# A change to a kernel

A Trainium2 kernel in Tile for eight cores. Each change is traced through the code before it is run; then its result is given, and at the end why.

## The inputs

From the reference program:

~~~python
kernel_name = 'mk_sandwich_d1_jaxref_r4_1c79d3'
~~~

The reference program's inputs, by name, type and shape, before any split over the cores:

~~~text
L0_attn_hidden_states: bfloat16 [4, 1024, 256]
L0_attn_Wq: bfloat16 [256, 256]
L0_attn_Wk: bfloat16 [256, 256]
L0_attn_fc1_w: bfloat16 [16, 1]
L0_attn_fc1_b: bfloat16 [16]
L0_attn_fc2_w: bfloat16 [256, 16]
L0_attn_fc2_b: bfloat16 [256]
L0_ffn_gate_w: bfloat16 [256, 8]
L0_ffn_gate_b: bfloat16 [8]
L0_ffn_w1: bfloat16 [8, 256, 1024]
L0_ffn_b1: bfloat16 [8, 1024]
L0_ffn_w2: bfloat16 [8, 1024, 256]
L0_ffn_b2: bfloat16 [8, 256]
~~~

## The kernel

This version passes the check below.

~~~python
import numpy as np
import ml_dtypes
import concourse.bass as bass
from concourse import mybir
from concourse.libnrt import (
    TRN2_NUM_CORES_PER_NODE,
    PhysicalAddress,
    get_dma_mask_from_physical,
    logical_to_physical_core_id,
)
from concourse.kernels.custom_comms.operand import DstId, remote_transfer
F32 = mybir.dt.float32
F16 = mybir.dt.float16
I32 = mybir.dt.int32
BF = mybir.dt.bfloat16
U32 = mybir.dt.uint32
AF = mybir.ActivationFunctionType
OP = mybir.AluOpType
EPS = 1e-5
NEG = -1e30
def input_shard_spec():
    return {"L0_attn_hidden_states": (("core_a", "core_b"), None, None)}
def _plan(node):
    phys = [logical_to_physical_core_id(lg, node, trn_type="TRN2") for lg in range(TRN2_NUM_CORES_PER_NODE)]
    plan = {}
    for lg, ps in enumerate(phys):
        chip = phys[lg - lg % 8 : lg - lg % 8 + 8]
        masks = [get_dma_mask_from_physical(p, chip[0]) for p in chip]
        plan[ps] = (lg % 8, chip[0], masks[lg % 8], sum(bin(m).count("1") for m in masks))
    return plan
def _tables():
    d = 256
    inv = (np.float32(32.0) ** (-np.arange(0, d, 2, dtype=np.float32) / np.float32(d))).astype(np.float32)
    pos = np.arange(1024, dtype=np.float32)
    ang = (inv[:, None] * pos[None, :]).astype(np.float32)
    return (
        np.cos(ang).astype(ml_dtypes.bfloat16),
        np.sin(ang).astype(ml_dtypes.bfloat16),
    )
def _consts():
    cos, sin = _tables()
    qi, oi, ki = np.meshgrid(np.arange(128), np.arange(2), np.arange(128), indexing="ij")
    order = np.arange(1024).reshape(4, 128, 2).transpose(0, 2, 1)
    rope = np.stack([t.astype(np.float32)[:, order] for t in (cos, sin)], axis=1)
    dyn = np.zeros((2, 128, 1280), np.float32)
    for c in range(2):
        dyn[c, :, 0:256] = np.where(2 * ki + oi <= 2 * qi + c, 0.0, NEG).reshape(128, 256)
        dyn[c, :, 256:1280] = rope[:, :, :, c].reshape(128, 1024)
    rope = np.ascontiguousarray(rope.reshape(128, 2048)).astype(ml_dtypes.bfloat16)
    dyn = dyn.astype(ml_dtypes.bfloat16)
    mats = np.zeros((128, 384), np.float32)
    mats[:, 0:128] = np.eye(128)
    mats[:, 128:256] = np.triu(np.ones((128, 128)), 1)
    mats[:, 256:384] = 1.0
    mats = mats.astype(ml_dtypes.bfloat16)
    iota = np.broadcast_to(np.arange(1, 513, dtype=np.float16)[None], (128, 512))
    io = np.zeros((128, 16), np.float32)
    io[:, 0:8] = np.arange(8)[None]
    io[:, 8:16] = np.arange(128)[:, None] + 128 * np.arange(8)[None]
    raw = np.concatenate([np.ascontiguousarray(iota).view(np.int16), io.view(np.int16)], axis=1)
    return dyn, rope, mats, np.ascontiguousarray(raw).view(ml_dtypes.bfloat16)
def kernel(tc, ins, outs):
    nc = tc.nc
    x = ins["L0_attn_hidden_states"]
    out = outs[0]
    wq, wk = ins["L0_attn_Wq"], ins["L0_attn_Wk"]
    fc1w, fc1b = ins["L0_attn_fc1_w"], ins["L0_attn_fc1_b"]
    fc2w, fc2b = ins["L0_attn_fc2_w"], ins["L0_attn_fc2_b"]
    gw, gb = ins["L0_ffn_gate_w"], ins["L0_ffn_gate_b"]
    w1, b1, w2, b2 = ins["L0_ffn_w1"], ins["L0_ffn_b1"], ins["L0_ffn_w2"], ins["L0_ffn_b2"]
    ET = mybir.EngineType
    dyn_np, rope_np, mats_np, raw_np = _consts()
    dyn_d = nc.inline_tensor(dyn_np, name="c_dyn")
    rope_d = nc.inline_tensor(rope_np, name="c_rope")
    mats_d = nc.inline_tensor(mats_np, name="c_mats")
    raw_d = nc.inline_tensor(raw_np, name="c_raw")
    import contextlib
    with contextlib.ExitStack() as es:
        P = es.enter_context(tc.sbuf_pool(name="pers", bufs=1))
        att = contextlib.ExitStack()
        W = att.enter_context(tc.sbuf_pool(name="work", bufs=2))
        def st(shape, dt, name):
            return P.tile(shape, dt, name=name)
        xa = [W.tile([128, 2, 2, 256], BF, name=f"x{h}", bufs=1) for h in range(2)]
        xv = x[0].rearrange("(i p o) d -> p i o d", o=2, p=128)
        for h in range(2):
            nc.sync.dma_start(out=xa[h][:], in_=xv[:, 2 * h : 2 * h + 2])
        def xtile(j):
            return xa[j // 4][:, (j % 4) // 2, j % 2]
        c = nc.sync.snap(nc.sync.partition_id() % 2)
        xo = st([128, 4, 256], BF, "xo")
        cst = st([128, 384], BF, "cst")
        nc.scalar.dma_start(out=cst[:], in_=mats_d[:, :])
        ident, UT, ONE = cst[:, 0:128], cst[:, 128:256], cst[:, 256:384]
        wqk = st([128, 2, 2, 256], BF, "wqk")
        nc.scalar.dma_start(out=wqk[:, 0], in_=wk[:, :].rearrange("(h p) d -> p h d", p=128))
        nc.scalar.dma_start(out=wqk[:, 1], in_=wq[:, :].rearrange("(h p) d -> p h d", p=128))
        cst2 = W.tile([128, 2048], BF, name="cst2", bufs=1)
        cs = cst2[:].rearrange("p (k j q) -> p k j q", k=2, q=128)
        rope_v = rope_d[:, :].rearrange("p (k j q) -> p k j q", k=2, q=128)
        nc.sync.dma_start(out=cs[:, :, 0:4], in_=rope_v[:, :, 0:4])
        dyn = st([128, 1280], BF, "dyn")
        nc.sync.dma_start(out=dyn[:], in_=dyn_d[:, :, :][bass.ds(c, 1)][0])
        nc.sync.dma_start(out=cs[:, :, 4:8], in_=rope_v[:, :, 4:8])
        maskt = dyn[:, 0:256]
        csq = dyn[:, 256:1280].rearrange("p (k i q) -> p k i q", k=2, q=128)
        nc.sync.dma_start(
            out=xo[:], in_=x[0].rearrange("(i p o) d -> o p i d", o=2, p=128)[bass.ds(c, 1)][0]
        )
        fw = st([128, 2, 113], BF, "fw")
        nc.gpsimd.memset(fw[:], 0.0)
        fws = st([128, 2, 17], BF, "fws")
        nc.gpsimd.dma_start(out=fws[:, :, 0:16], in_=fc2w[:, :].rearrange("(h p) k -> p h k", p=128))
        nc.gpsimd.dma_start(out=fws[:, :, 16:17], in_=fc2b[:].rearrange("(h p k) -> p h k", p=128, k=1))
        gwt = st([128, 2, 8], BF, "gwt")
        nc.gpsimd.dma_start(out=gwt[:], in_=gw[:, :].rearrange("(h p) e -> p h e", p=128))
        f1 = st([128, 2, 16], BF, "f1")
        nc.gpsimd.dma_start(out=f1[:, 0], in_=fc1w[:, :].rearrange("a b -> b a").partition_broadcast(128))
        nc.gpsimd.dma_start(out=f1[:, 1], in_=fc1b[:].partition_broadcast(128))
        gbt = st([128, 8], BF, "gbt")
        nc.gpsimd.dma_start(out=gbt[:], in_=gb[:].partition_broadcast(128))
        b1r = st([80, 128], BF, "b1r")
        nc.gpsimd.dma_start(out=b1r[0:64], in_=b1[:, :].rearrange("e (f p) -> (e f) p", p=128))
        nc.gpsimd.dma_start(out=b1r[64:80], in_=b2[:, :].rearrange("e (h p) -> (e h) p", p=128))
        w1t = [st([128, 2, 1024], BF, f"w1t{e}") for e in range(8)]
        w2t = [st([128, 8, 256], BF, f"w2t{e}") for e in range(8)]
        raw = st([128, 544], BF, "raw")
        for e in range(8):
            nc.sync.dma_start(out=w1t[e][:], in_=w1[e].rearrange("(h p) f -> p h f", p=128))
            nc.sync.dma_start(out=w2t[e][:], in_=w2[e].rearrange("(f p) d -> p f d", p=128))
            if e == 0:
                nc.sync.dma_start(out=raw[:], in_=raw_d[:, :])
        iota = raw[:, 0:512].bitcast(F16)
        iot = raw[:, 512:544].bitcast(F32)
        io8 = iot[:, 0:8]
        zz = st([128, 512], BF, "zz")
        nc.vector.memset(zz[:], 0.0)
        mhalf = st([128, 8], F32, "mhalf")
        nc.gpsimd.memset(mhalf[:], -0.5)
        H = [st([128, 113], BF, f"H{i}") for i in range(4)]
        for i in range(4):
            nc.vector.memset(H[i][:], 0.0)
            nc.vector.memset(H[i][:, 64:65], 1.0)
            nc.vector.memset(H[i][:, 112:113], 1.0)
        Fm = st([113, 264], BF, "Fm")
        nc.vector.memset(Fm[:], 0.0)
        onesf = st([128, 8], F32, "onesf")
        nc.vector.memset(onesf[:], 1.0)
        epst = st([128, 1], F32, "epst")
        nc.vector.memset(epst[:], EPS)
        every = [st([128, 8, 256], BF, f"every{i}") for i in range(4)]
        yT = st([128, 2, 1536], BF, "yT")
        yes = [st([128, 2, 512], BF, f"ye{k}") for k in range(2)]
        nc.vector.memset(yes[0][:], 0.0)
        nc.vector.memset(yes[1][:], 0.0)
        def rstd(out_ap, var_ap, n, name, pool):
            t = pool.tile([128, n], F32, name=name + "ln", bufs=4)
            nc.scalar.activation(out=t[:], in_=var_ap, func=AF.Ln, bias=epst[:, 0:1])
            nc.scalar.activation(out=out_ap, in_=t[:], func=AF.Exp, scale=-0.5)
        def junk(n, cols=512):
            for _ in range(n):
                nc.tensor.matmul(jk[:, 0:cols], zz[:, 0:128], zz[:, 0:cols], start=True, stop=True)
        xnT = [st([128, 2, 512], BF, f"xnT{g}") for g in range(2)]
        wT = [st([128, 2, 256], BF, f"wT{k}") for k in range(2)]
        kT = [st([128, 2, 512], BF, f"kT{g}") for g in range(2)]
        qT = [st([128, 2, 256], BF, f"qT{g}") for g in range(2)]
        xoT = [st([128, 2, 256], BF, f"xoT{p}") for p in range(2)]
        rawx = st([128, 4, 8], F32, "rawx")
        nG = st([128, 8], F32, "nG")
        oacc = [st([128, 1], F32, f"oacc{i}") for i in range(4)]
        x1 = [st([128, 256], F32, f"x1{i}") for i in range(4)]
        hib = st([128, 4, 256], BF, "hib")
        c2 = st([128, 4], F32, "c2")
        lg = [st([128, 8], F32, f"lg{i}") for i in range(4)]
        mx = st([128, 4, 8], F32, "mx")
        mi = st([128, 4, 8], U32, "mi")
        b1c = st([128, 80], F32, "b1c")
        b2c = b1c[:, 64:80]
        with tc.psum_pool(name="psA", bufs=2) as PS, tc.manual_schedule(
            engines={ET.PE, ET.Activation, ET.DVE, ET.Pool}
        ):
            nc.scalar.preload_act_table_set("natural_log_exp_and_others")
            cP = nc.tensor.snap(nc.tensor.partition_id() % 2)
            jk = PS.tile([128, 512], F32, name="jk", tag="sc")
            junk(8)
            def wload(k):
                pt = PS.tile([128, 2, 256], BF, name="pt", tag="tp")
                for dh in range(2):
                    for ih in range(2):
                        nc.tensor.transpose(
                            pt[:, ih, dh * 128 : (dh + 1) * 128],
                            wqk[:, k, dh, ih * 128 : (ih + 1) * 128],
                            ident,
                        )
                nc.scalar.copy(out=wT[k][:], in_=pt[:])
            mvs, rs = {}, {}
            def ln1_stats(p):
                mv = W.tile([128, 2, 2], F32, name="l1mv", bufs=4)
                s6 = W.tile([128, 2, 6], F32, name="l1s6", bufs=4)
                for t in range(2):
                    nc.vector.bn_stats(out=s6[:, t], in_=xtile(2 * p + t))
                for t in range(2):
                    nc.vector.bn_aggr(out=mv[:, t], in_=s6[:, t])
                r = W.tile([128, 2], F32, name="l1r", bufs=4)
                rstd(r[:], mv[:, :, 1], 2, "l1", W)
                mvs[p], rs[p] = mv, r
            def ln1_apply(p):
                mv, r = mvs[p], rs[p]
                pt = PS.tile([128, 2, 256], BF, name="ptx", tag="tp")
                for t in range(2):
                    xn = W.tile([128, 256], BF, name="xn", bufs=4)
                    nc.vector.tensor_scalar(
                        out=xn[:], in0=xtile(2 * p + t), scalar1=mv[:, t, 0:1], scalar2=r[:, t : t + 1],
                        op0=OP.subtract, op1=OP.mult,
                    )
                    for h in range(2):
                        nc.tensor.transpose(
                            pt[:, h, t * 128 : (t + 1) * 128], xn[:, h * 128 : (h + 1) * 128], ident
                        )
                nc.scalar.copy(out=xnT[p // 2][:, :, (p % 2) * 256 : (p % 2 + 1) * 256], in_=pt[:])
            kr, qr = {}, {}
            def kproj(g):
                kr[g] = W.tile([128, 2, 512], BF, name="kr")
                for dh in range(2):
                    pk = PS.tile([128, 512], F32, name="pk", tag="pj")
                    for ih in range(2):
                        nc.tensor.matmul(
                            pk[:], wT[0][:, ih, dh * 128 : (dh + 1) * 128], xnT[g][:, ih],
                            start=(ih == 0), stop=(ih == 1),
                        )
                    nc.scalar.copy(out=kr[g][:, dh], in_=pk[:])
            def qproj(g):
                qr[g] = W.tile([128, 2, 256], BF, name="qr")
                pk = PS.tile([128, 2, 256], F32, name="pk", tag="pj")
                for dh in range(2):
                    for ih in range(2):
                        own = xnT[g][:, ih].rearrange("p (i o q) -> p o i q", o=2, q=128)[:, bass.ds(cP, 1)][:, 0]
                        nc.tensor.matmul(
                            pk[:, dh], wT[1][:, ih, dh * 128 : (dh + 1) * 128], own,
                            start=(ih == 0), stop=(ih == 1),
                        )
                nc.scalar.copy(out=qr[g][:], in_=pk[:])
            def rope(dst, src, cosap, sinap, shape, eng=None):
                eng = eng or nc.vector
                a = W.tile([128] + shape, BF, name="ra", tag="ra%d" % len(shape))
                b = W.tile([128] + shape, BF, name="rb", tag="rb%d" % len(shape))
                eng.tensor_mul(out=a[:], in0=src, in1=cosap)
                eng.tensor_mul(out=b[:], in0=src, in1=sinap)
                eng.tensor_sub(out=dst[:, 0], in0=a[:, 0], in1=b[:, 1])
                eng.tensor_add(out=dst[:, 1], in0=a[:, 1], in1=b[:, 0])
            def krope(g):
                t = [
                    cs[:, k, 4 * g : 4 * g + 4, :].rearrange("p j q -> p (j q)").unsqueeze(1).to_broadcast([128, 2, 512])
                    for k in range(2)
                ]
                rope(kT[g][:], kr[g][:], t[0], t[1], [2, 512])
            def qrope(g, eng=None):
                t = [
                    csq[:, k, 2 * g : 2 * g + 2, :].unsqueeze(1).to_broadcast([128, 2, 2, 128])
                    for k in range(2)
                ]
                v = lambda ap: ap.rearrange("p h (i q) -> p h i q", q=128)
                rope(v(qT[g][:]), v(qr[g][:]), t[0], t[1], [2, 2, 128], eng)
            def rawT(p):
                px = PS.tile([128, 2, 256], BF, name="px", tag="pj")
                for t in range(2):
                    for h in range(2):
                        nc.tensor.transpose(
                            px[:, h, t * 128 : (t + 1) * 128], xo[:, 2 * p + t, h * 128 : (h + 1) * 128], ident
                        )
                nc.scalar.copy(out=xoT[p][:], in_=px[:])
            ln1_stats(0)
            ln1_stats(1)
            wload(0)
            junk(1)
            ln1_apply(0)
            junk(1)
            ln1_stats(2)
            ln1_apply(1)
            ln1_stats(3)
            wload(1)
            kproj(0)
            ln1_apply(2)
            qproj(0)
            ln1_apply(3)
            def score(i):
                nfull = 256 * i + 256
                ps = PS.tile([128, 1024], F32, name="ps", tag="sc")
                for b0 in range(0, nfull, 512):
                    n = min(512, nfull - b0)
                    last = b0 + n == nfull
                    for dh in range(2):
                        nc.tensor.matmul(
                            ps[:, b0 : b0 + n], qT[i // 2][:, dh, (i % 2) * 128 : (i % 2 + 1) * 128],
                            kT[b0 // 512][:, dh, 0:n], start=(dh == 0), stop=(dh == 1),
                        )
                        if last and dh == 0:
                            nc.tensor.matmul(
                                ps[:, 256 * i : 256 * i + 256], ident, maskt, start=False, stop=False,
                                skip_group_check=True,
                            )
                ex = W.tile([128, 1024], BF, name="ex")
                nc.scalar.activation(
                    out=ex[:, :nfull], in_=ps[:, :nfull], func=AF.Exp, scale=1.0 / 16, accum_out=oacc[i][:]
                )
            krope(0)
            kproj(1)
            qrope(0)
            qproj(1)
            krope(1)
            qrope(1)
            nc.gpsimd.tensor_copy(out=fw[:, :, 0:16], in_=fws[:, :, 0:16])
            nc.gpsimd.tensor_copy(out=fw[:, :, 32:48], in_=fws[:, :, 0:16])
            nc.gpsimd.tensor_copy(out=fw[:, :, 96:112], in_=fws[:, :, 0:16])
            nc.gpsimd.tensor_copy(out=fw[:, :, 64:65], in_=fws[:, :, 16:17])
            nc.gpsimd.tensor_copy(out=fw[:, :, 112:113], in_=fws[:, :, 16:17])
            for i in range(4):
                nc.gpsimd.memset(every[i][:].rearrange("p r d -> p (r d)").bitcast(F32), 0.0)
            pf = PS.tile([128, 384], BF, name="pf", tag="tp")
            for h in range(2):
                nc.tensor.transpose(pf[0:113, h * 128 : (h + 1) * 128], fw[:, h], ident)
            nc.tensor.transpose(pf[:, 256:336], b1r[:], cst[0:80, 0:80])
            nc.scalar.copy(out=Fm[0:65, 0:256], in_=pf[0:65, 0:256])
            nc.scalar.copy(out=b1c[:], in_=pf[:, 256:336])
            score(0)
            score(1)
            rawT(0)
            rawT(1)
            pg0 = PS.tile([128, 64], F32, name="pg0", tag="pj")
            for h in range(2):
                nc.tensor.matmul(pg0[0:113, 0:8], fw[:, h], gwt[:, h], start=(h == 0), stop=(h == 1))
            for h in range(2):
                nc.tensor.matmul(pg0[:, 8:16], ONE, gwt[:, h], start=(h == 0), stop=(h == 1))
            for i in range(4):
                for h in range(2):
                    nc.tensor.matmul(
                        pg0[:, 16 + 8 * i : 24 + 8 * i], xoT[i // 2][:, h, (i % 2) * 128 : (i % 2 + 1) * 128], gwt[:, h],
                        start=(h == 0), stop=(h == 1),
                    )
            nc.scalar.copy(out=Fm[0:65, 256:264], in_=pg0[0:65, 0:8])
            fhi = st([113, 8], BF, "fhi")
            nc.scalar.copy(out=fhi[96:113], in_=pg0[96:113, 0:8])
            nc.vector.tensor_sub(out=Fm[96:113, 256:264], in0=pg0[96:113, 0:8], in1=fhi[96:113])
            nc.scalar.activation(out=nG[:], in_=pg0[:, 8:16], func=AF.Copy, scale=-1.0)
            nc.scalar.copy(out=rawx[:].rearrange("p i e -> p (i e)"), in_=pg0[:, 16:48])
            py = {}
            r2, r3, mva, mvb, lx, ht, pht = {}, {}, {}, {}, {}, {}, {}
            def chain(i):
                def fc_a():
                    ht[i] = W.tile([128, 16], F32, name="ht", bufs=4)
                    nc.vector.scalar_tensor_tensor(
                        out=ht[i][:], in0=f1[:, 0], scalar=oacc[i][:, 0:1], in1=f1[:, 1], op0=OP.mult, op1=OP.add
                    )
                def fc_b():
                    nc.vector.tensor_scalar_max(
                        out=H[i][:, 0:112].rearrange("p (a k) -> p a k", k=16)[:, 0:7:6, :],
                        in0=ht[i][:].unsqueeze(1).to_broadcast([128, 2, 16]), scalar1=0.0,
                    )
                def fc_c():
                    nc.vector.scalar_tensor_tensor(
                        out=H[i][:, 32:48], in0=ht[i][:], scalar=0.0, in1=H[i][:, 0:16], op0=OP.max, op1=OP.subtract
                    )
                    ph = PS.tile([113, 128], BF, name="ph", tag="tp")
                    nc.tensor.transpose(ph[:], H[i][:], ident)
                    pht[i] = ph
                def fc_d():
                    HT = W.tile([113, 128], BF, name="HT")
                    nc.vector.tensor_copy(out=HT[:], in_=pht[i][:])
                    py[i] = PS.tile([128, 264], F32, name="py", tag="tp" if i == 2 else "pj")
                    nc.tensor.matmul(py[i][:], HT[:], Fm[:], start=True, stop=True)
                def y_stats():
                    s6 = W.tile([128, 6], F32, name="s6a", bufs=4)
                    mva[i] = s6, W.tile([128, 2], F32, name="mva", bufs=4)
                    nc.vector.bn_stats(out=s6[:], in_=py[i][:, 0:256])
                def y_aggr():
                    s6, mva[i] = mva[i]
                    nc.vector.bn_aggr(out=mva[i][:], in_=s6[:])
                def y_rstd():
                    ve = W.tile([128, 1], F32, name="ve2", bufs=4)
                    r2[i] = W.tile([128, 1], F32, name="r2", bufs=4)
                    nc.vector.tensor_scalar_add(out=ve[:], in0=mva[i][:, 1:2], scalar1=EPS)
                    nc.gpsimd.tensor_tensor(out=r2[i][:], in0=ve[:], in1=mhalf[:, 0:1], op=OP.pow)
                def x_make():
                    nc.vector.scalar_tensor_tensor(
                        out=x1[i][:], in0=py[i][:, 0:256], scalar=r2[i][:, 0:1], in1=xo[:, i],
                        op0=OP.mult, op1=OP.add,
                    )
                def l_make():
                    lx[i] = W.tile([128, 8], F32, name="lx", bufs=4)
                    nc.vector.scalar_tensor_tensor(
                        out=lx[i][:], in0=py[i][:, 256:264], scalar=r2[i][:, 0:1], in1=rawx[:, i],
                        op0=OP.mult, op1=OP.add,
                    )
                def x_stats():
                    s6 = W.tile([128, 6], F32, name="s6b", bufs=4)
                    mvb[i] = s6, W.tile([128, 2], F32, name="mvb", bufs=4)
                    nc.vector.bn_stats(out=s6[:], in_=x1[i][:])
                def x_aggr():
                    s6, mvb[i] = mvb[i]
                    nc.vector.bn_aggr(out=mvb[i][:], in_=s6[:])
                    r3[i] = W.tile([128, 1], F32, name="r3", bufs=4)
                    rstd(r3[i][:], mvb[i][:, 1:2], 1, "l3", W)
                def l_mean():
                    nc.vector.scalar_tensor_tensor(
                        out=lx[i][:], in0=nG[:], scalar=mvb[i][:, 0:1], in1=lx[i][:], op0=OP.mult, op1=OP.add
                    )
                def l_scale():
                    nc.vector.scalar_tensor_tensor(
                        out=lg[i][:], in0=lx[i][:], scalar=r3[i][:, 0:1], in1=gbt[:], op0=OP.mult, op1=OP.add
                    )
                def top_v():
                    nc.vector.max(out=mx[:, i], in_=lg[i][:])
                def top_i():
                    nc.vector.max_index(out=mi[:, i], in_max=mx[:, i], in_values=lg[i][:])
                return [
                    (0.15, 0.13, fc_a), (0.09, 0.13, fc_b), (0.09, 0.4, fc_c), (0.13, 0.45, fc_d),
                    (0.33, 0.13, y_stats), (0.08, 0.13, y_aggr), (0.07, 0.75, y_rstd),
                    (0.40, 0.0, x_make), (0.14, 0.0, l_make), (0.34, 0.13, x_stats),
                    (0.08, 0.13, x_aggr), (0.14, 0.5, l_mean), (0.14, 0.13, l_scale),
                    (0.08, 0.13, top_v), (0.08, 0.0, top_i),
                ]
            def finish(i):
                nm = W.tile([128, 1], F32, name="nm3", bufs=4)
                nc.gpsimd.tensor_scalar(
                    out=c2[:, i : i + 1], in0=mva[i][:, 0:1], scalar1=r2[i][:, 0:1], scalar2=-1.0,
                    op0=OP.mult, op1=OP.mult,
                )
                nc.gpsimd.tensor_scalar(
                    out=nm[:], in0=mvb[i][:, 0:1], scalar1=r3[i][:, 0:1], scalar2=-1.0, op0=OP.mult, op1=OP.mult
                )
                nc.scalar.activation(
                    out=hib[:, i], in_=x1[i][:], func=AF.Identity, scale=r3[i][:, 0:1], bias=nm[:, 0:1]
                )
            score(2)
            chains = [chain(i) for i in range(4)]
            ready = [0.0, 0.5, 1.9, 3.1]
            now = 0.0
            closed = 0
            steps = 0
            while any(chains):
                live = [i for i in range(4) if chains[i]]
                i = min(live, key=lambda k: (max(ready[k], now), k))
                cost, wait, step = chains[i].pop(0)
                now = max(ready[i], now) + cost
                ready[i] = now + wait
                step()
                steps += 1
                if steps == 6:
                    score(3)
                while closed < 4 and not chains[closed]:
                    finish(closed)
                    closed += 1
            jk = PS.tile([128, 512], F32, name="jk", tag="sc")
            junk(18)
        att.close()
        W = es.enter_context(tc.sbuf_pool(name="workB", bufs=2))
        with tc.psum_pool(name="psR", bufs=1) as PS, tc.manual_schedule(
            engines={ET.PE, ET.Activation, ET.DVE, ET.Pool}
        ):
            mif = st([128, 4, 2], F32, "mif")
            nc.vector.tensor_copy(out=mif[:], in_=mi[:, :, 0:2])
            oh = st([128, 2, 4, 8], F32, "oh")
            nc.vector.tensor_tensor(
                out=oh[:], in0=io8.unsqueeze(1).unsqueeze(1).to_broadcast([128, 2, 4, 8]),
                in1=mif[:].rearrange("p i k -> p k i").unsqueeze(3).to_broadcast([128, 2, 4, 8]), op=OP.is_equal,
            )
            mask = st([128, 4, 8], BF, "mask")
            nc.vector.tensor_add(out=mask[:], in0=oh[:, 0], in1=oh[:, 1])
            dd = st([128, 4], F32, "dd")
            nc.vector.tensor_sub(out=dd[:], in0=mx[:, :, 1], in1=mx[:, :, 0])
            ee = st([128, 4, 2], F32, "ee")
            nc.scalar.activation(out=ee[:, :, 1], in_=dd[:], func=AF.Exp)
            nc.scalar.preload_act_table_set("gelu_and_others")
            x1t = [st([128, 256], F32, f"x1t{i}") for i in range(4)]
            for i in range(4):
                nc.gpsimd.tensor_scalar_add(out=x1t[i][:], in0=x1[i][:], scalar1=c2[:, i : i + 1])
            wt = st([128, 4, 2], F32, "wt")
            r1 = st([128, 4, 8], F32, "r1")
            regs = st([1, 3, 8], I32, "regs")
            if True:
                jk = PS.tile([128, 512], F32, name="jk")
                ptot = PS.tile([128, 8], F32, name="ptot")
                for i in range(4):
                    nc.tensor.matmul(ptot[:], ONE, mask[:, i], start=(i == 0), stop=(i == 3))
                prk = PS.tile([128, 4, 8], F32, name="prk")
                for i in range(4):
                    for j in range(i + 1):
                        nc.tensor.matmul(
                            prk[:, i], UT if j == i else ONE, mask[:, j], start=(j == 0), stop=(j == i)
                        )
                junk(6)
                tot9 = st([128, 9], F32, "tot9")
                nc.vector.memset(tot9[:, 0:1], 0.0)
                tot = tot9[:, 1:9]
                nc.vector.tensor_copy(out=tot[:], in_=ptot[:])
                nc.vector.tensor_scalar_max(out=regs[:, 0], in0=tot[0:1], scalar1=1.0)
                rk = st([128, 4, 8], F32, "rk")
                nc.vector.tensor_copy(out=rk[:], in_=prk[:])
                nc.vector.scalar_tensor_tensor(
                    out=r1[:], in0=prk[:], scalar=1.0, in1=mask[:], op0=OP.add, op1=OP.mult
                )
                cum = st([128, 8], F32, "cum")
                nc.vector.tensor_tensor_scan(
                    out=cum[:], data0=onesf[:], data1=tot[:], initial=0.0, op0=OP.mult, op1=OP.add
                )
                fill = st([1, 8], F32, "fill")
                nc.vector.scalar_tensor_tensor(
                    out=fill[:], in0=tot9[0:1, 0:8], scalar=-256.0, in1=tot[0:1], op0=OP.add, op1=OP.add
                )
                nc.vector.tensor_scalar(
                    out=regs[:, 2], in0=fill[:], scalar1=-1.0, scalar2=1.0, op0=OP.mult, op1=OP.max
                )
                base = st([128, 8], F32, "base")
                nc.vector.tensor_sub(out=base[:], in0=cum[:], in1=tot[:])
                nc.vector.tensor_copy(out=regs[:, 1], in_=base[0:1])
            nc.vector.tensor_scalar_add(out=ee[:, :, 0], in0=ee[:, :, 1], scalar1=1.0)
            nc.vector.reciprocal(out=wt[:, :, 0], in_=ee[:, :, 0])
            nc.vector.tensor_mul(out=wt[:, :, 1], in0=wt[:, :, 0], in1=ee[:, :, 1])
        def load8(eng, which, lo, hi, why):
            _, vs = nc.values_load_multi_w_load_instructions(
                regs[0:1, which, :], engines=(eng,), min_val=lo, max_val=hi,
                skip_runtime_bounds_check_because=why,
            )
            return vs
        sh = {}
        for eng, et in ((nc.vector, ET.DVE), (nc.tensor, ET.PE), (nc.scalar, ET.Activation)):
            ns = load8(et, 0, 1, 512, "counts of 512 tokens, clamped to at least 1")
            srs = [eng.shape_register(e) for e in range(8)]
            for g in range(2):
                eng.move_shape(srs[4 * g : 4 * g + 4], [[(1, n)] for n in ns[4 * g : 4 * g + 4]])
            sh[et] = srs
        shV, shP, shA = sh[ET.DVE], sh[ET.PE], sh[ET.Activation]
        PT = st([128, 8, 512], BF, "PT")
        rows = st([128, 2, 512], F16, "rows")
        wrow = st([128, 2, 512], BF, "wrow")
        with tc.psum_pool(name="psB", bufs=2) as PS, tc.manual_schedule(
            engines={ET.PE, ET.Activation, ET.DVE}
        ):
            Pm, xg, hT, py, pg = {}, {}, {}, {}, {}
            def onehot(e):
                Pm[e] = W.tile([128, 4, 512], BF, name="Pm", bufs=3)
                for i in range(4):
                    nc.vector.tensor_scalar(
                        out=Pm[e][:, i].shape_from_register(shV[e]), in0=iota.shape_from_register(shV[e]),
                        scalar1=r1[:, i, e : e + 1], scalar2=None, op0=OP.is_equal,
                    )
            def gather(e, k):
                h, i = divmod(k, 4)
                if k == 0:
                    xg[e] = W.tile([128, 2, 512], BF, name="xg", bufs=2)
                if i == 0:
                    pg[e] = PS.tile([128, 512], F32, name="pg", tag="g", bufs=1)
                nc.tensor.matmul(
                    pg[e][:].shape_from_register(shP[e]), hib[:, i, h * 128 : (h + 1) * 128],
                    Pm[e][:, i].shape_from_register(shP[e]), start=(i == 0), stop=(i == 3),
                )
                if i == 3:
                    nc.vector.tensor_copy(
                        out=xg[e][:, h].shape_from_register(shV[e]), in_=pg[e][:].shape_from_register(shV[e])
                    )
            def ffn1(e, f):
                if f == 0:
                    hT[e] = W.tile([128, 8, 512], BF, name="hT", bufs=3)
                p = PS.tile([128, 512], F32, name="phh", tag="h", bufs=3)
                if e or f > 3:
                    nc.tensor.matmul(
                        p[:].shape_from_register(shJ[e]), zz[:, 0:128], zz[:].shape_from_register(shJ[e]),
                        start=True, stop=True,
                    )
                else:
                    nc.tensor.matmul(p[:, 0:384], zz[:, 0:128], zz[:, 0:384], start=True, stop=True)
                for h in range(2):
                    nc.tensor.matmul(
                        p[:].shape_from_register(shP[e]), w1t[e][:, h, f * 128 : (f + 1) * 128],
                        xg[e][:, h].shape_from_register(shP[e]), start=(h == 0), stop=(h == 1),
                    )
                nc.scalar.activation(
                    out=hT[e][:, f].shape_from_register(shA[e]), in_=p[:].shape_from_register(shA[e]),
                    func=AF.Gelu, bias=b1c[:, e * 8 + f : e * 8 + f + 1],
                )
            def ffn2(e, f):
                if f == 0:
                    py[e] = [PS.tile([128, 512], F32, name="pyy", tag="y", bufs=4) for _ in range(2)]
                for h in range(2):
                    nc.tensor.matmul(
                        py[e][h][:].shape_from_register(shP[e]), w2t[e][:, f, h * 128 : (h + 1) * 128],
                        hT[e][:, f].shape_from_register(shP[e]), start=(f == 0), stop=(f == 7),
                    )
            def store(e):
                ye = yes[e % 2]
                for h in range(2):
                    nc.vector.tensor_scalar_add(
                        out=ye[:, h].shape_from_register(shV[e]), in0=py[e][h][:].shape_from_register(shV[e]),
                        scalar1=b2c[:, e * 2 + h : e * 2 + h + 1],
                    )
                nc.vector.tensor_copy(out=yT[:, :, bass.ds(bases[e], 512)], in_=ye[:])
            ab = {}
            def scatter_eq(q):
                ab[q] = W.tile([128, 2, 512], BF, name="ab", bufs=8)
                nc.vector.tensor_scalar(
                    out=ab[q][:], in0=rows[:], scalar1=iot[:, 8 + q : 9 + q], scalar2=None, op0=OP.is_equal
                )
                nc.gpsimd.tensor_mul(out=ab[q][:], in0=ab[q][:], in1=wrow[:])
            def scatter_add(q):
                nc.vector.tensor_add(out=PT[:, q], in0=ab[q][:, 0], in1=ab[q][:, 1])
            onehot(0)
            onehot(1)
            for k in range(8):
                gather(0, k)
            sr = st([128, 4, 8], F32, "sr")
            nc.vector.tensor_add(out=sr[:], in0=rk[:], in1=base[:].unsqueeze(1).to_broadcast([128, 4, 8]))
            sk = st([128, 2, 4, 8], F32, "sk")
            nc.vector.tensor_mul(
                out=sk[:], in0=oh[:], in1=sr[:].unsqueeze(1).to_broadcast([128, 2, 4, 8])
            )
            s16 = st([128, 2, 4], F32, "s16")
            nc.vector.tensor_reduce(out=s16[:], in_=sk[:], axis=mybir.AxisListType.X, op=OP.add)
            s16h = st([128, 2, 4], F16, "s16h")
            nc.vector.tensor_copy(out=s16h[:], in_=s16[:])
            wth = st([128, 2, 4], BF, "wth")
            nc.vector.tensor_copy(out=wth[:], in_=wt[:].rearrange("p i k -> p k i"))
            bases = load8(ET.DVE, 1, 0, 1024, "a sum of counts of at most 1024 picks")
            shJ = [nc.tensor.shape_register(8 + e) for e in range(8)]
            def spread():
                p = PS.tile([128, 512], F32, name="phh", tag="h", bufs=3)
                for n, (src, dt, dst) in enumerate(((s16h, F16, rows), (wth, BF, wrow))):
                    nc.tensor.matmul(
                        p[0:8, n * 128 : (n + 1) * 128], src[:].rearrange("p k i -> p (k i)"), ident,
                        start=True, stop=True,
                    )
                    line = st([8, 128], dt, f"line{n}")
                    nc.vector.tensor_copy(out=line[:], in_=p[0:8, n * 128 : (n + 1) * 128])
                    d = nc.dram_tensor(f"line_d{n}", [8, 128], dt)
                    eng = nc.sync if n == 0 else nc.gpsimd
                    eng.dma_start(out=d[:, :], in_=line[:])
                    eng.dma_start(
                        out=dst[:].rearrange("p k t -> p (k t)"),
                        in_=d[:, :].rearrange("a b -> (a b)").partition_broadcast(128),
                    )
            jk = PS.tile([128, 512], F32, name="phh", tag="h", bufs=3)
            junk(1, 384)
            LAG = 8
            for t in range(64 + LAG):
                e, f = divmod(t, 8)
                if t == 4:
                    ns = load8(ET.PE, 2, 1, 256, "256 less two counts, clamped to at least 1")
                    for g in range(2):
                        nc.tensor.move_shape(shJ[4 * g : 4 * g + 4], [[(1, n)] for n in ns[4 * g : 4 * g + 4]])
                if t < 64:
                    ffn1(e, f)
                if t >= LAG:
                    ffn2(*divmod(t - LAG, 8))
                for k in ((0, 1), (2, 3), (), (4, 5), (6, 7), (), (), ())[f]:
                    if e + 1 < 8:
                        gather(e + 1, k)
                if f == 2 and 2 <= e < 8:
                    store(e - 2)
                if t == 3:
                    jk = PS.tile([128, 512], F32, name="phh", tag="h", bufs=3)
                    junk(2)
                    spread()
                if f == 1 and e == 0:
                    onehot(2)
                if f == 5 and e + 3 < 8:
                    onehot(e + 3)
                if f in (6, 7) and 1 <= e < 5:
                    scatter_eq(2 * e + f - 8)
                if f in (5, 6, 7) and 5 <= e < 8 and 3 * e + f - 20 < 8:
                    scatter_add(3 * e + f - 20)
                if t == 65:
                    store(6)
            store(7)
            jk = PS.tile([128, 512], F32, name="phh", tag="h", bufs=3)
            junk(8, 256)
        yq = w2t[0]
        fin = [st([128, 256], BF, f"fin{i}") for i in range(4)]
        with tc.psum_pool(name="psC", bufs=2) as PS, tc.manual_schedule(
            engines={ET.PE, ET.Activation, ET.DVE, ET.Pool}
        ):
            po = [PS.tile([128, 256], F32, name="po", bufs=4) for _ in range(4)]
            for q in range(8):
                pq = PS.tile([128, 256], BF, name="pq", bufs=4)
                for h in range(2):
                    nc.tensor.transpose(pq[:, h * 128 : (h + 1) * 128], yT[:, h, q * 128 : (q + 1) * 128], ident)
                if q % 2:
                    nc.scalar.copy(out=yq[:, q], in_=pq[:])
                else:
                    nc.vector.tensor_copy(out=yq[:, q], in_=pq[:])
            def combine(i):
                for q in range(8):
                    nc.tensor.matmul(
                        po[i][:], PT[:, q, i * 128 : (i + 1) * 128], yq[:, q], start=(q == 0), stop=(q == 7)
                    )
            def last(i):
                s6 = W.tile([128, 6], F32, name="s64", bufs=4)
                mv4 = W.tile([128, 2], F32, name="mv4", bufs=4)
                r4 = W.tile([128, 1], F32, name="r4", bufs=4)
                z = W.tile([128, 256], F32, name="z")
                nc.vector.bn_stats(out=s6[:], in_=po[i][:])
                nc.vector.bn_aggr(out=mv4[:], in_=s6[:])
                rstd(r4[:], mv4[:, 1:2], 1, "l4", W)
                nc.vector.tensor_scalar(
                    out=z[:], in0=po[i][:], scalar1=mv4[:, 0:1], scalar2=None, op0=OP.subtract
                )
                nc.vector.scalar_tensor_tensor(
                    out=fin[i][:], in0=z[:], scalar=r4[:, 0:1], in1=x1t[i][:], op0=OP.mult, op1=OP.add
                )
            nc.scalar.preload_act_table_set("natural_log_exp_and_others")
            for i in range(4):
                combine(i)
                last(i)
        ov = out[:, :, :].rearrange("b (i p o) d -> i p b (o d)", o=2, p=128)
        with tc.collective(
            replica_groups=[list(range(8))], shared_outs=[t[:] for t in every], sems=4
        ) as cc:
            for arm in tc.SwitchCoreId([ET.Pool], n=128 if _plan(0) == _plan(1) else 512):
                rank, to, mask, total = _plan(arm.node_id_4 & 1)[arm.pa.phys]
                pa = PhysicalAddress.from_phys(to)
                for i in range(4):
                    cc.remote_dma_fused(
                        [
                            remote_transfer(
                                dst_ids=[DstId(rid=pa.rid, pnc=pa.pnc)], dma_engine_mask=mask,
                                remote_sem=cc.sems[i].sem, src=fin[i][:], dst=every[i][:, rank],
                            )
                        ]
                    )
                if rank == 0:
                    for i in range(4):
                        cc.wait_inc(cc.sems[i], total, acquire=[every[i][:]])
            for i in range(4):
                ev = every[i][:].rearrange("p (b o) d -> p b (o d)", o=2)
                for h in range(2):
                    eng = nc.scalar if h and i > 1 else nc.sync
                    eng.dma_start(out=ov[i, :, 2 * h : 2 * h + 2], in_=ev[:, 2 * h : 2 * h + 2])
~~~

## The check

Each version is built for the chip and then run in the instruction-level simulator with its race detector on. The run must end, and the outputs must be finite and agree with the reference within bounds. A version can fail by a data race, a semaphore race, a deadlock, NaN or inf, wrong values, a read of memory that it has not written, or a refusal by the build. The simulator fills memory that was never written with NaN and refuses most reads of bytes that still belong to an earlier tile. Tile gives a tile its slot at its first write; tiles of one tag take their slots in the order in which the code first writes them, while other ready work may be reordered; a deadlock over slots is found when the kernel is built.

## Change 1, to the kernel above

~~~diff
--- before.py
+++ after.py
@@ -340,7 +340,6 @@
             nc.scalar.copy(out=Fm[0:65, 256:264], in_=pg0[0:65, 0:8])
             fhi = st([113, 8], BF, "fhi")
             nc.scalar.copy(out=fhi[96:113], in_=pg0[96:113, 0:8])
-            nc.vector.tensor_sub(out=Fm[96:113, 256:264], in0=pg0[96:113, 0:8], in1=fhi[96:113])
             nc.scalar.activation(out=nG[:], in_=pg0[:, 8:16], func=AF.Copy, scale=-1.0)
             nc.scalar.copy(out=rawx[:].rearrange("p i e -> p (i e)"), in_=pg0[:, 16:48])
             py = {}
@@ -366,7 +365,7 @@
                 def fc_d():
                     HT = W.tile([113, 128], BF, name="HT")
                     nc.vector.tensor_copy(out=HT[:], in_=pht[i][:])
-                    py[i] = PS.tile([128, 264], F32, name="py", tag="tp" if i == 2 else "pj")
+                    py[i] = PS.tile([128, 264], F32, name="py", tag="pj" if i < 2 else "sc")
                     nc.tensor.matmul(py[i][:], HT[:], Fm[:], start=True, stop=True)
                 def y_stats():
                     s6 = W.tile([128, 6], F32, name="s6a", bufs=4)
@@ -413,44 +412,46 @@
                 def top_i():
                     nc.vector.max_index(out=mi[:, i], in_max=mx[:, i], in_values=lg[i][:])
                 return [
-                    (0.15, 0.13, fc_a), (0.09, 0.13, fc_b), (0.09, 0.4, fc_c), (0.13, 0.45, fc_d),
-                    (0.33, 0.13, y_stats), (0.08, 0.13, y_aggr), (0.07, 0.75, y_rstd),
-                    (0.40, 0.0, x_make), (0.14, 0.0, l_make), (0.34, 0.13, x_stats),
-                    (0.08, 0.13, x_aggr), (0.14, 0.5, l_mean), (0.14, 0.13, l_scale),
-                    (0.08, 0.13, top_v), (0.08, 0.0, top_i),
+                    (0.15, 0.13, fc_a), (0.09, 0.13, fc_b), (0.09, 0.47, fc_c), (0.13, 0.5, fc_d),
+                    (0.33, 0.13, y_stats), (0.08, 0.13, y_aggr), (0.07, 0.74, y_rstd),
+                    (0.40, 0.06, x_make), (0.34, 0.13, x_stats), (0.08, 0.13, x_aggr), (0.14, 0.0, l_make),
+                    (0.14, 0.3, l_mean), (0.14, 0.13, l_scale), (0.08, 0.13, top_v), (0.08, 0.0, top_i),
                 ]
             def finish(i):
                 nm = W.tile([128, 1], F32, name="nm3", bufs=4)
                 nc.gpsimd.tensor_scalar(
+                    out=nm[:], in0=mvb[i][:, 0:1], scalar1=r3[i][:, 0:1], scalar2=-1.0, op0=OP.mult, op1=OP.mult
+                )
+                nc.scalar.activation(
+                    out=hib[:, i], in_=x1[i][:], func=AF.Identity, scale=r3[i][:, 0:1], bias=nm[:, 0:1]
+                )
+            score(2)
+            chains = [chain(i) for i in range(4)]
+            for k in range(3):
+                for i in range(2):
+                    chains[i].pop(0)[2]()
+            score(3)
+            nc.vector.tensor_sub(out=Fm[96:113, 256:264], in0=pg0[96:113, 0:8], in1=fhi[96:113])
+            now, ready = 0.64, [0.9, 1.0, 1.4, 3.2]
+            while any(chains):
+                live = [i for i in range(4) if chains[i]]
+                now = max(now, min(ready[i] for i in live))
+                i = max((k for k in live if ready[k] <= now), key=lambda k: (sum(a + b for a, b, _ in chains[k]), -k))
+                cost, wait, step = chains[i].pop(0)
+                now += cost
+                ready[i] = now + wait
+                step()
+            for i in range(4):
+                finish(i)
+            x1t = [st([128, 256], F32, f"x1t{i}") for i in range(4)]
+            for i in range(4):
+                nc.gpsimd.tensor_scalar(
                     out=c2[:, i : i + 1], in0=mva[i][:, 0:1], scalar1=r2[i][:, 0:1], scalar2=-1.0,
                     op0=OP.mult, op1=OP.mult,
                 )
-                nc.gpsimd.tensor_scalar(
-                    out=nm[:], in0=mvb[i][:, 0:1], scalar1=r3[i][:, 0:1], scalar2=-1.0, op0=OP.mult, op1=OP.mult
-                )
-                nc.scalar.activation(
-                    out=hib[:, i], in_=x1[i][:], func=AF.Identity, scale=r3[i][:, 0:1], bias=nm[:, 0:1]
-                )
-            score(2)
-            chains = [chain(i) for i in range(4)]
-            ready = [0.0, 0.5, 1.9, 3.1]
-            now = 0.0
-            closed = 0
-            steps = 0
-            while any(chains):
-                live = [i for i in range(4) if chains[i]]
-                i = min(live, key=lambda k: (max(ready[k], now), k))
-                cost, wait, step = chains[i].pop(0)
-                now = max(ready[i], now) + cost
-                ready[i] = now + wait
-                step()
-                steps += 1
-                if steps == 6:
-                    score(3)
-                while closed < 4 and not chains[closed]:
-                    finish(closed)
-                    closed += 1
-            jk = PS.tile([128, 512], F32, name="jk", tag="sc")
+            for i in range(4):
+                nc.gpsimd.tensor_scalar_add(out=x1t[i][:], in0=x1[i][:], scalar1=c2[:, i : i + 1])
+            jk = PS.tile([128, 512], F32, name="jk", tag="tp")
             junk(18)
         att.close()
         W = es.enter_context(tc.sbuf_pool(name="workB", bufs=2))
@@ -471,9 +472,6 @@
             ee = st([128, 4, 2], F32, "ee")
             nc.scalar.activation(out=ee[:, :, 1], in_=dd[:], func=AF.Exp)
             nc.scalar.preload_act_table_set("gelu_and_others")
-            x1t = [st([128, 256], F32, f"x1t{i}") for i in range(4)]
-            for i in range(4):
-                nc.gpsimd.tensor_scalar_add(out=x1t[i][:], in0=x1[i][:], scalar1=c2[:, i : i + 1])
             wt = st([128, 4, 2], F32, "wt")
             r1 = st([128, 4, 8], F32, "r1")
             regs = st([1, 3, 8], I32, "regs")
@@ -623,11 +621,12 @@
             shJ = [nc.tensor.shape_register(8 + e) for e in range(8)]
             def spread():
                 p = PS.tile([128, 512], F32, name="phh", tag="h", bufs=3)
-                for n, (src, dt, dst) in enumerate(((s16h, F16, rows), (wth, BF, wrow))):
+                for n, src in enumerate((s16h, wth)):
                     nc.tensor.matmul(
                         p[0:8, n * 128 : (n + 1) * 128], src[:].rearrange("p k i -> p (k i)"), ident,
                         start=True, stop=True,
                     )
+                for n, (dt, dst) in enumerate(((F16, rows), (BF, wrow))):
                     line = st([8, 128], dt, f"line{n}")
                     nc.vector.tensor_copy(out=line[:], in_=p[0:8, n * 128 : (n + 1) * 128])
                     d = nc.dram_tensor(f"line_d{n}", [8, 128], dt)
@@ -650,23 +649,24 @@
                     ffn1(e, f)
                 if t >= LAG:
                     ffn2(*divmod(t - LAG, 8))
-                for k in ((0, 1), (2, 3), (), (4, 5), (6, 7), (), (), ())[f]:
+                for k in ((0, 1), (2, 3), (), (), (4, 5), (6, 7), (), ())[f]:
                     if e + 1 < 8:
                         gather(e + 1, k)
                 if f == 2 and 2 <= e < 8:
                     store(e - 2)
-                if t == 3:
+                if t == 1:
                     jk = PS.tile([128, 512], F32, name="phh", tag="h", bufs=3)
                     junk(2)
+                if t == 2:
                     spread()
-                if f == 1 and e == 0:
+                if t == 3:
                     onehot(2)
                 if f == 5 and e + 3 < 8:
                     onehot(e + 3)
                 if f in (6, 7) and 1 <= e < 5:
                     scatter_eq(2 * e + f - 8)
-                if f in (5, 6, 7) and 5 <= e < 8 and 3 * e + f - 20 < 8:
-                    scatter_add(3 * e + f - 20)
+                if f in (6, 7) and 3 <= e < 7:
+                    scatter_add(2 * e + f - 12)
                 if t == 65:
                     store(6)
             store(7)
~~~

### Trace

1. The diff, hunk by hunk.
 - a: the `tensor_sub` into `Fm[96:113, 256:264]` leaves its place after `fhi`. It reads `pg0` (PSUM, tag "pj") and `fhi`.
 - b: `py[i]` takes tag "pj" for i < 2 and "sc" for i of 2 and 3. Before, py[2] used "tp" and the others "pj".
 - c: step costs change, and `l_make` moves behind `x_aggr`.
 - d: the chain loop is rewritten. Steps 0 to 2 of chains 0 and 1 are hand-interleaved, then come `score(3)` and the moved sub, then a priority loop. All four `finish` calls follow.
 - e: the c2 products and `x1t`, on Pool before and after, move to the end of psA, and the last `jk` takes tag "tp". The old `x1t` block in psR goes.
 - f: `spread` issues both matmuls before either copy.
 - g: main loop. Gathers 4..7 move to f = 4, 5; junk moves to t = 1, spread to t = 2, `onehot(2)` to t = 3; `scatter_add` gets a new index.

2. Hunk a. Does the sub still write Fm before a matmul reads it? The reader is `nc.tensor.matmul(py[i][:], HT[:], Fm[:], ...)` in `fc_d`, index 3 of the chain list. The hand loop `for k in range(3): for i in range(2)` pops fc_a, fc_b and fc_c only. The sub is written next, and the first `fc_d` comes inside the while loop. The rest of Fm comes from the memset and the two scalar copies into rows 0:65. The order holds, and Tile makes the semaphore from the access history.

3. Is pg0 still in its slot when the later sub reads it? "pj" has two slots. Its last tiles in code order are px (rawT 0), px (rawT 1), pg0, py[0], py[1]. py[0] takes the slot of the older px and py[1] takes pg0's slot. py[1]'s first write is on PE, after pg0's readers: three scalar copies or activations and the sub. DVE runs the sub before either HT copy, so the wait points backwards in DVE order. The sub needs `fhi`, whose ScalarE copy precedes the exps of scores 2 and 3. That closes.

4. Hunk b, banks. "sc" is 1024 fp32 = 4 KiB = 2 banks, times 2 = 4. "tp" is one bank times 2, "pj" one bank times 2. The total is 8, the whole PSUM. py is 264 × 4 = 1056 bytes, inside the first bank of an sc slot. jk on "tp" is 512 × 4 = 2048 bytes, exactly one bank, and a tp slot was already padded to a bank. There is no growth.

5. "sc" order: jk A, ps0 B, ps1 A, ps2 B, ps3 A, then py[2], py[3]. py[2] takes B, freed by exp 2; py[3] takes A, freed by exp 3. Could py[2]'s matmul wait on something behind it on PE? exp 2 needs score(2) and exp 3 needs score(3), both emitted before any `fc_d`. score(3) needs slot A from exp 1, which precedes it on ScalarE. There is no cycle. The matmul has `start=True`, so leftover score bits in that bank are cleared.

6. Hunk d by hand. The remaining sum from fc_d on is 0.63 + 0.46 + 0.21 + 0.81 + 0.46 + 0.47 + 0.21 + 0.14 + 0.44 + 0.27 + 0.21 + 0.08 = 4.39; a full chain is 5.45. now = 0.64 goes to 0.9: fc_d(0), now 1.03; fc_d(1), now 1.16; at 1.4 fc_a(2), now 1.55; y_stats(0), 1.88; fc_b(2), 1.97; y_stats(1), 2.30; fc_c(2), 2.39; y_aggr(0), y_aggr(1); y_rstd(0) at 2.60, y_rstd(1) at 2.68; fc_d(2) at 2.86; fc_a(3) at 3.2; x_make(0) at 3.41; fc_b(3); y_stats(2); fc_c(3) near 4.23; fc_d(3) later. The loop always has a live chain with ready <= now because now is raised to the minimum, so `max` never sees an empty sequence.

7. "tp" under that order: ptx, pf, ph0, ph1, ph2, ph3, jk. ph0 and ph1 are live together in two slots; ptx and pf have only ScalarE readers emitted earlier. ph2 is transposed after the HT copy of ph0 was emitted (fc_d(0)), ph3 after fc_d(1). The final jk takes ph2's slot, read in fc_d(2). `HT` with bufs=2: HT2 waits for py[0]'s matmul, already issued. Closed.

8. Hunk c. Does `l_make` after `x_aggr` leave `l_mean` correct? l_make writes `lx[i]` from py, r2 and rawx; l_mean then reads lx and mvb, and l_scale reads r3. mvb becomes the tile in x_aggr, before l_mean. py[i] merely lives longer; with four py tiles and four slots, none is reused while needed. The arithmetic is unchanged.

9. PE and ScalarE order in psA: score 2, T ph0, T ph1, score 3, mm py0, mm py1. T ph0 waits on H[0], which waits on exp 0, emitted long before. exp 3 sits before any `l3` Ln. The Ln results feed l_scale only afterwards. No wait closes a loop.

10. Hunk e. c2 and nm read mva, r2, mvb and r3, each with bufs=4 and one tile per chain, so none is recycled. `finish` runs when all names are tiles. Each `c2[:, i:i+1]` is written before the second loop's x1t add on Pool reads it. Pool touches SBUF only. The skill's GPSIMD page warns that consecutive Pool instructions are no barrier between its cores; here each partition is read by the core that wrote it, and Tile also tracks the pair. x1t is read later by `last`, under the same Python name.

11. Space for x1t while "work" is open: `st` takes its 4 KiB from the persistent pool "pers", as before. Work holds about 35 KB, made of xa 4096, cst2 4096, xn 2048, kr 4096, qr 2048, the ra/rb pairs 12288, ex 4096 and small tiles. workB holds 59392 bytes (Pm 12288, xg 4096, hT 24576, ab 16384, z 2048) and small tiles, beside the same persistent tiles. The earlier peak is therefore well below the later, unchanged one.

12. Hunk f. The second matmul's `start=True` hits the same bank and quadrant as the first. The PSUM page says first_mm clears bits, not data, and the columns 0:128 and 128:256 are disjoint with no accumulation afterwards. Both results stand when the copies read. Each `line`, DRAM tensor and destination keeps its pairing: n = 0 rows F16, n = 1 wrow BF.

13. Hunk g, spread at t = 2. s16h and wth are written on DVE before the loop. "h" order: jk, phh f0, f1, jk, f2, spread p, f3. Each reader (Gelu, or the line copy) is emitted before the third tile after it is first written, and jk has no reader. Between t = 2 and t = 3 DVE does the line copies before onehot(2).

14. Gathers: for e, k = 0..3 at f = 0, 1 and 4..7 at f = 4, 5, so xg[e+1] is complete before ffn1(e+1, 0). `pg` has one slot; k = 4 waits for the k = 3 copy emitted at f = 1. xg[e+1] takes xg[e-1]'s slot, last read by ffn1(e-1, 7). Pm: onehot(2) at t = 3 precedes gather(2, 0) at t = 8; onehot(3) at t = 5 takes Pm[0]'s slot, already consumed. onehot(7) at e = 4 precedes gather(7) at e = 6.

15. scatter_add q = 2e + f - 12: e = 3 gives 0, 1; e = 4 gives 2, 3; e = 6 gives 6, 7. All eight PT rows are written once. scatter_eq makes 0, 1 at e = 1 and 6, 7 at e = 4, two trips earlier. With 8 ab slots nothing is recycled, and the DVE add waits on the Pool multiply through Tile. That Pool multiply waits on DMAs and earlier DVE work only.

16. Weighing: no fault was found. The riskiest new access is the late read of pg0 by the moved sub, with Fm's write close to its use. It closes because that line stands ahead of the while loop's first `fc_d`, and py[1] is the first tile that can take pg0's slot. Next riskiest are py[2] and py[3] in "sc", closed by exps emitted ahead of them. The forecast is a pass.

Verdict before the run: it passes the check (chance of passing: 92 in 100).

### Result

The version passed the check.

## Why change 1 passed

A near version deadlocked:

~~~text
concourse.bass_interp.DeadlockException: Deadlock detected!
Tile py_532 (needed by I-533, InstMatmult from kernel.py::369) is waiting for a slot of tag 'pj' of pool 'psA' (bufs=2); all of that tag's slots are held by py_486, py_490.
If the tiles on a line above must be live at the same time, raise bufs= for their tag or give some of them another tag.
Core 0, ins I-546, InstBNStats from kernel.py::373 deadlocked waiting for instruction I-533, InstMatmult from kernel.py::369 to complete in instruction I-546
Core 0, ins I-547, InstTensorScalarPtr from kernel.py::383 deadlocked waiting for instruction I-546, InstBNStats from kernel.py::373 to start in instruction I-547
[cut]
~~~

From that version to this one:

~~~diff
--- before.py
+++ after.py
@@ -366,5 +366,5 @@
                     HT = W.tile([113, 128], BF, name="HT")
                     nc.vector.tensor_copy(out=HT[:], in_=pht[i][:])
-                    py[i] = PS.tile([128, 264], F32, name="py", tag="tp" if i == 2 else "pj")
+                    py[i] = PS.tile([128, 264], F32, name="py", tag="pj" if i < 2 else "sc")
                     nc.tensor.matmul(py[i][:], HT[:], Fm[:], start=True, stop=True)
                 def y_stats():
@@ -452,5 +452,5 @@
             for i in range(4):
                 nc.gpsimd.tensor_scalar_add(out=x1t[i][:], in0=x1[i][:], scalar1=c2[:, i : i + 1])
-            jk = PS.tile([128, 512], F32, name="jk", tag="sc")
+            jk = PS.tile([128, 512], F32, name="jk", tag="tp")
             junk(18)
         att.close()
~~~

The easiest place to break was slot reuse by the fourth py tile. The new step list moves `l_make` behind `x_aggr`, and `l_make` is the last reader of `py[i]`, so each py bank stays held longer.

Working the new loop by hand, `fc_d(3)` falls at 4.80 and `y_stats(3)` at 5.68, while chain 0 still owes `x_aggr` and `l_make`. In the near version `tag="tp" if i == 2 else "pj"` puts py[3] on "pj", whose two slots py[0] and py[1] hold. The message says exactly this: py_532 waits for "pj", held by py_486 and py_490. The ids likely stand for py[3], py[0] and py[1].

I-546, the BNStats, waits for I-533, and I-547 waits for I-546 to start; by the hand order these are likely `y_stats(3)` and `x_make(2)`. `l_make(0)`, which would free a slot, stands behind them in the fixed DVE order. That is a cycle.

The rule, from the message and the code: the instruction that frees a slot must not stand, in its own engine's order, behind one that waits on the slot's next tile. `tag="pj" if i < 2 else "sc"` gives four py tiles four slots; the "sc" slots are freed by the exps of scores 2 and 3, issued earlier.

The passing kernel had py[3] on "pj" too, but its `l_make` followed `x_make` directly, so `l_make(0)` came out near 3.5, and `y_stats(3)` no earlier than 4.5.

On a chip. No chip run of this version is shown, and a pass in the simulator leaves that open.

The trace in hindsight. The forecast was right. Step 8 decided it, with "four py tiles and four slots, none is reused while needed"; step 5 supports it by showing the exps ahead of every `fc_d`. Step 6's hand run stops before `fc_d(3)`, so the ordering that kills the near version was not reached.

Step 3 is false twice. "py[0] takes the slot of the older px": by alternation pg0 takes the older px's slot and py[0] takes that of `rawT(1)`. "three scalar copies or activations": there are four ScalarE reads of pg0, into `Fm`, `fhi`, `nG` and `rawx`. The conclusion on pg0 is unaffected.

The result settles the slot-order doubts in "pj", "sc" and "tp".

To carry over. When a reordered step list moves a PSUM tile's last reader later, replay the emitted engine order and check that the reader freeing each slot comes before any same-engine instruction that waits on the slot's next tile.
